# A change to a kernel

A Trainium2 kernel in raw Bass. Each change is traced through the code before it is run; then its result is given, and at the end why.

## The inputs

The reference program's inputs, by name, type and shape:

~~~text
x: float32 [8, 256, 128]
ctx_1024: float32 [8, 64, 128]
mask_BxSxS2_bk0: bool [8, 256, 64]
L0_xattn_ln1_g: float32 [128]
L0_xattn_ln1_b: float32 [128]
L0_xattn_ln2_g: float32 [128]
L0_xattn_ln2_b: float32 [128]
L0_xattn_ln3_g: float32 [128]
L0_xattn_ln3_b: float32 [128]
L0_xattn_a1_wq: float32 [128, 128]
L0_xattn_a1_wk: float32 [128, 128]
L0_xattn_a1_wv: float32 [128, 128]
L0_xattn_a1_wo: float32 [128, 128]
L0_xattn_a1_bo: float32 [128]
L0_xattn_a2_wq: float32 [128, 128]
L0_xattn_a2_wk: float32 [128, 128]
L0_xattn_a2_wv: float32 [128, 128]
L0_xattn_a2_wo: float32 [128, 128]
L0_xattn_a2_bo: float32 [128]
L0_xattn_ff_w1: float32 [128, 1024]
L0_xattn_ff_b1: float32 [1024]
L0_xattn_ff_w2: float32 [512, 128]
L0_xattn_ff_b2: float32 [128]
L0_xattn_d_q1: float32 [1]
L0_xattn_d_k1: float32 [1]
L0_xattn_d_v1: float32 [1]
L0_xattn_d_w1: float32 [1]
L0_xattn_d_q2: float32 [1]
L0_xattn_d_k2: float32 [1]
L0_xattn_d_v2: float32 [1]
L0_xattn_d_w2: float32 [1]
L1_xattn_qn_w: float32 [128]
L1_xattn_qn_b: float32 [128]
L1_xattn_cn_w: float32 [128]
L1_xattn_cn_b: float32 [128]
L1_xattn_n2_w: float32 [128]
L1_xattn_n2_b: float32 [128]
L1_xattn_q_w: float32 [128, 128]
L1_xattn_kv_w: float32 [128, 256]
L1_xattn_proj_w: float32 [128, 128]
L1_xattn_proj_b: float32 [128]
L1_xattn_fc1_w: float32 [128, 512]
L1_xattn_fc1_b: float32 [512]
L1_xattn_fc2_w: float32 [512, 128]
L1_xattn_fc2_b: float32 [128]
L2_xattn_W_qkv: float32 [384, 128]
L2_xattn_b_qkv: float32 [384]
L2_xattn_W_o: float32 [128, 128]
L2_xattn_b_o: float32 [128]
L2_xattn_ln_gamma: float32 [128]
L2_xattn_ln_beta: float32 [128]
L3_xattn_sa_wq: float32 [128, 128]
L3_xattn_sa_bq: float32 [128]
L3_xattn_sa_wk: float32 [128, 128]
L3_xattn_sa_bk: float32 [128]
L3_xattn_sa_wv: float32 [128, 128]
L3_xattn_sa_bv: float32 [128]
L3_xattn_sa_wo: float32 [128, 128]
L3_xattn_sa_bo: float32 [128]
L3_xattn_ca_wq: float32 [128, 128]
L3_xattn_ca_bq: float32 [128]
L3_xattn_ca_wk: float32 [128, 128]
L3_xattn_ca_bk: float32 [128]
L3_xattn_ca_wv: float32 [128, 128]
L3_xattn_ca_bv: float32 [128]
L3_xattn_ca_wo: float32 [128, 128]
L3_xattn_ca_bo: float32 [128]
L3_xattn_ln1_g: float32 [128]
L3_xattn_ln1_b: float32 [128]
L3_xattn_ln2_g: float32 [128]
L3_xattn_ln2_b: float32 [128]
L3_xattn_ln3_g: float32 [128]
L3_xattn_ln3_b: float32 [128]
L3_xattn_router_w: float32 [128, 8]
L3_xattn_router_b: float32 [8]
L3_xattn_e_w1: float32 [8, 128, 512]
L3_xattn_e_b1: float32 [8, 512]
L3_xattn_e_w2: float32 [8, 512, 128]
L3_xattn_e_b2: float32 [8, 128]
~~~

## The kernel

This version passes the check below. Parts that the changes do not touch are left out, as marked.

~~~python
from collections import Counter
from contextlib import ExitStack
import numpy as np
import concourse.bass as bass
from concourse import mybir
F32 = mybir.dt.float32
BF16 = mybir.dt.bfloat16
F16 = mybir.dt.float16
U8 = mybir.dt.uint8
I8 = mybir.dt.int8
ALU = mybir.AluOpType
ACT = mybir.ActivationFunctionType
AX = mybir.AxisListType
P = 128
NBATCH = 8
SEQ = 256
CTX = 64
D = 128
H = 16
DH = D // H
QUADS = 4
# ... lines 22 to 24 left out
SCALE = float(DH) ** -0.5
# ... lines 26 to 31 left out
NCHUNK = NBATCH * SEQ // CHUNK
class Attention:
    def __init__(self, name, over_self, causal=False, masked=False, norm="pre", bias=True):
        self.name, self.over_self, self.causal, self.masked = name, over_self, causal, masked
        self.norm, self.bias = norm, bias
        self.keys = SEQ if over_self else CTX
        self.last = 4
        self.lo, self.hi = 1, 3
        self.shape()
        self.units = NBATCH * self.per_batch
        self.steps = 2 * self.per_batch
        self.table, n, m, s = {}, 0, 0, 0
        for p in range(self.first, self.last + 1):
            for t in range(self.steps):
                for j, items in enumerate(self.rounds[t % self.per_batch]):
                    kinds = [kind[0] for kind, _ in items if 0 <= self.batch(p, t, kind[0]) < NBATCH]
                    if kinds:
                        self.table[p, t, j] = (n, m, s)
                        n, m = n + 1, m + sum(self.parts[kind] for kind in kinds)
                        s += bool(set(kinds) & set("QK")) and not self.quant
# ... lines 52 to 56 left out
    def batch(self, p, t, kind):
        return 2 * p + (t - self.delay.get(kind, 0)) // self.per_batch + self.ahead[kind]
# ... lines 59 to 63 left out
    def round(self, p, t, j):
        if t < 0:
            p, t = p - 1, t + self.steps
        if j >= len(self.rounds[t % self.per_batch]):
            return None
        if isinstance(p, int):
            at = self.table.get((p, t, j))
            return at and (self.ordinal(at[0]), *at[1:], at[0] % 2)
        at = self.table[self.lo, t, j]
        return (*(a + g * (p - self.lo) for a, g in zip(at, self.growth)), at[0] % 2)
    def rounds_before(self, p, t):
        if t < 0:
            p, t = p - 1, t + self.steps
        if isinstance(p, int):
            return 1 + self.ordinal(max((at[0] for key, at in self.table.items() if key < (p, t, 0)), default=-1))
        t = next(x for x in range(t, self.steps) if self.rounds[x % self.per_batch])
        return self.round(p, t, 0)[0]
# ... lines 81 to 106 left out
class QuantAttention(Attention):
    quant = True
    lag = 4
    ahead = {"Q": 1, "K": 1, "V": 1, "T": 2, "N": 2, "C": 1, "G": -1, "O": -1, "M": 0}
    parts = {"Q": 1, "K": 1, "V": 1, "T": 0, "G": 0}
    def shape(self):
        self.heads = UNIT // self.keys
        self.per_batch = 2 * H // self.heads
        if self.over_self:
# ... lines 116 to 121 stand in the diff
        if not self.over_self:
            self.delay["V"] = 1
        self.norm_step = 4 if self.over_self else 0
        self.norm_end = 5 if self.over_self else 0
        self.first = -1 if self.over_self else -2
class FloatAttention(Attention):
    quant = False
    heads = QUADS
    per_batch = QUADS
    ahead = {"Q": 1, "K": 1, "V": 1, "T": 2, "N": 2, "C": 1, "G": -2, "O": -1, "D": -2, "M": 0}
    delay = {}
    parts = {"Q": 0, "K": 1, "V": 0, "T": 0, "G": 0}
    def shape(self):
        q, q2 = (("Q0", 0), ("Q1", 256)), (("Q2", 0), ("Q3", 256))
        k, k2 = (("K0", 0), ("K1", 256)), (("K2", 0), ("K3", 256))
        v, g, turn = (("V", 0),), (("G", 0),), (("T", 0),)
# ... lines 138 to 174 left out
STEPS = ["q1", "k1", "v1", "w1", "q2", "k2", "v2", "w2"]
def counts(layer):
    if isinstance(layer, FeedForward):
        n = NCHUNK * layer.tiles
        c = dict(bn=NBATCH, stats=NBATCH, eps_added=NBATCH, rstd=NBATCH, z=NBATCH, x_based=NBATCH,
                 chunk_turned=NCHUNK, chunk_hT=NCHUNK, up=n, act=n, down=n if layer.experts > 1 else NCHUNK,
                 taken=NCHUNK * layer.experts)
        if layer.norm == "post":
            c["x_scaled"] = NBATCH
        if layer.gated:
            c["gated"] = n
        if layer.experts > 1:
            c.update(hT_part=2 * NCHUNK, u_hi=n // 4, split=n, chain=NCHUNK * layer.chain, routed=NCHUNK * 3, route_exp=NCHUNK * 2, logits=NCHUNK * 3)
        return c
    n = layer.units
    c = dict(round_done=layer.total[0], round_free=layer.total[0], part=layer.total[1], hi_part=layer.total[2],
             bn=NBATCH, stats=NBATCH, eps_added=NBATCH, rstd=NBATCH, z=NBATCH, x_based=NBATCH, context_out=NBATCH)
    if layer.norm == "post":
        c["x_scaled"] = NBATCH
    if layer.norm == "none":
        for name in ("bn", "stats", "eps_added"):
            del c[name]
    if layer.quant:
        c.update(scored=n, maxed=n, exped=n, raw_sum=n // 2, summed=n // 2, normed=n, turned=n, landed=n, valued=n,
# ... lines 199 to 205 stand in the diff
             exped=banks, valued=NBATCH * layer.value_steps, den_ready=NBATCH, context_ready=NBATCH)
    if layer.over_self:
        c["keyed"] = 4 * NBATCH
    else:
        c.update(staged=NBATCH, staged_v=NBATCH, ctx_done=6, ctx_hi=4, ctx_part=4, ctx_keyed=4, ctx_free=6)
        if layer.masked:
            c["staged_m"] = NBATCH
    return c
TOTAL, BASE = Counter(), []
for _layer in LAYERS:
    BASE.append(Counter(TOTAL))
    for _name, _count in counts(_layer).items():
# ... lines 218 to 228 left out
def live(index, count=NBATCH):
    return not isinstance(index, int) or 0 <= index < count
def wait(eng, sem, value):
    if not isinstance(value, int) or value > 0:
        eng.wait_ge(sem, value)
def wait_apart(eng, sem, value, order):
    eng.wait_ge(sem, value)
    if not isinstance(value, int):
        eng.sem_inc(order, 1)
def build(nc, ins, out):
    with ExitStack() as ctx:
        def sb(name, shape, dtype=F32):
            return ctx.enter_context(nc.sbuf_tensor("sb_" + name, shape, dtype))
        def bank(name, cols=512):
            return ctx.enter_context(nc.psum_tensor("ps_" + name, [P, cols], F32))
        X = sb("X", [P, NBATCH, 2, D])
# ... lines 245 to 251 left out
        inv_steps = sb("inv_steps", [P, len(STEPS)])
# ... lines 253 to 267 left out
        ctxT = sb("ctxT", [P, NBATCH, 2, CTX])
        ctx_rows = sb("ctx_rows", [P, 4, D])
        ctxN = sb("ctxN", [P, NBATCH, 2, CTX])
        mask_u8 = sb("mask_u8", [P, NBATCH, 2, CTX], U8)
        mask_b = sb("mask_b", [P, NBATCH, 2, CTX], BF16)
        maskT_u8 = sb("maskT_u8", [P, NBATCH, SEQ], U8)
        maskT_b = sb("maskT_b", [P, NBATCH, SEQ], BF16)
# ... lines 275 to 294 left out
        mask_in = sb("mask_in", [P, 2, 2, CTX], BF16)
        maskT_in = sb("maskT_in", [P, 2, SEQ], BF16)
        hi_part = sb("hi_part", [P, 2, 512], F16)
        QS = sb("QS", [P, 2, QUADS, SEQ], F16)
        KS = sb("KS", [P, 2, 512], F16)
        q8 = sb("q8", [P, 2, 512], I8)
# ... lines 301 to 308 left out
        VC16 = sb("VC16", [P, 2, H // 2, 32], F16)
# ... lines 310 to 337 left out
        SC = [bank("scores0", UNIT), bank("scores1", UNIT)]
        TP = [bank("turned0"), bank("turned1")]
        CO = bank("context")
        RD = bank("rounds")
        S = {n: ctx.enter_context(nc.semaphore("s_" + n)) for n in SEMAPHORES}
        loaded = {n: ctx.enter_context(nc.semaphore("s_load_" + n)) for n in LOAD_ORDER}
        dve_order = ctx.enter_context(nc.semaphore("s_dve_order"))
        pool_order = ctx.enter_context(nc.semaphore("s_pool_order"))
# ... lines 346 to 363 left out
        RDS = {True: [RD, RD], False: [RD, TP[1]]}
# ... lines 365 to 374 left out
        LOADS = {
# ... lines 376 to 380 left out
            "x_rest": [(X[:, 2:NBATCH, :, :], x_in[:, 2:NBATCH])],
# ... lines 382 to 395 left out
        N_LOADS = {k: 16 * len(v) for k, v in LOADS.items()}
# ... lines 397 to 399 left out
        def _(sp):
# ... lines 401 to 404 left out
            with sp.Fori(0, NBATCH // 2) as i:
# ... lines 406 to 409 left out
            sp.wait_ge(fin["stored"], 16 * NBATCH)
        @block.tensor
        def _(pe):
            def quant_scores(L, B, p, t):
                n, u, b = L.steps * p + t, t % L.per_batch, t // L.per_batch % 2
                if not live(n, L.units):
                    return
                wait(pe, S["exped"], B["exped"] + n - 1)
# ... lines 418 to 423 stand in the diff
                    group = slice(32 * (u % 4), 32 * (u % 4) + 32)
                    for h in (0, 512):
                        last = pe.matmul(dst[:, h:h + 512], QS[group, b, 0, tile:tile + P], KBD[group, b, h:h + 512],
                                         start=True, stop=True)
                else:
                    for g in range(2):
                        group = slice(64 * g, 64 * g + 64)
                        last = pe.matmul(dst[:, 512 * g:512 * g + 512], QS[group, b, 0, tile:tile + P],
                                         KBD[group, b, 0:8 * CTX], start=True, stop=True)
                last.then_inc(S["scored"], 1)
            def quant_turn(L, B, p, t):
                t -= L.lag
                n, ring = L.steps * p + t, t % 4
                if not live(n, L.units):
                    return
                made = "normed" if L.over_self else "rounded"
# ... lines 440 to 443 left out
                    last = pe.transpose(dst[:, P * k:P * k + P], E16[:, ring, P * k:P * k + P], ident16[:, :])
                last.then_inc(S["turned"], 1)
            def quant_values(L, B, p, t):
                t -= L.lag + 1
                n, u, b = L.steps * p + t, t % L.per_batch, t // L.per_batch % 2
                if not live(n, L.units):
                    return
# ... lines 451 to 456 stand in the diff
                        c = 256 * g + P * j
                        value = V16[:, b, j, 4 * g + u % 4, :] if L.over_self else VC16[:, b, 2 * g + j, :]
                        last = pe.matmul(CO[32 * g:32 * g + 32, at:at + P], value, src[:, c:c + P],
                                         start=(j == 0 and (u % 4 == 0 or not L.over_self)),
                                         stop=(j == 1 and (u % 4 == 3 or not L.over_self)), skip_group_check=True)
                last.then_inc(S["valued"], 1)
            def query_scores(L, B, p, t, k):
                n, u, b = L.steps * p + t, t % QUADS, t // QUADS % 2
                if not live(n, L.units):
                    return
                if u % 2 == 0 and k == 0:
                    wait(pe, S["round_free"], B["round_free"] + L.rounds_before(p, t - 2))
                if L.over_self and u % 2 == 0 and k == 0:
                    wait(pe, S["keyed"], B["keyed"] + 4 * L.batch(p, t, "M") + u + 2)
                if not L.over_self and u == 0 and k == 0:
                    wait(pe, S["staged"], B["staged"] + L.batch(p, t, "M") + 1)
                    if L.masked:
                        wait(pe, S["staged_m"], B["staged_m"] + L.batch(p, t, "M") + 1)
# ... lines 475 to 477 left out
                if not L.over_self:
                    for i in range(2):
                        last = pe.matmul(dst[:, 256 * i:256 * i + 256], QS[:, b, u, P * i:P * i + P],
                                         K_IN[:, b, 256 * u:256 * u + 256], start=(i == 0), stop=not L.masked,
                                         skip_group_check=True)
                    if L.masked:
                        last = pe.matmul(dst.rearrange("p (i g k) -> p i g k", i=2, g=4), ident_b[:, :],
                                         mask_in[:, b, :, None, :].to_broadcast([P, 2, 4, CTX]), start=False,
                                         stop=True, skip_group_check=True)
                else:
                    keys = KBD[:, b, UNIT * u:UNIT * u + UNIT].rearrange("p (g k) -> p g k", g=4)
                    i, heads, kn = (0, slice(0, 4), P) if k == 0 else (1, slice(2 * k - 2, 2 * k), SEQ)
                    view = dst.rearrange("p (g k) -> p g k", k=kn)
                    pe.matmul(view, QS[:, b, u, P * i:P * i + P], keys[:, heads, 0:kn], start=True, stop=False,
# ... lines 492 to 496 left out
            def turn_max(L, B, p, t):
                n, ring = L.steps * p + t - 1, (t - 1) % 2
                if not live(n, L.units):
# ... lines 500 to 508 left out
            def key_scores(L, B, p, t, k):
                n, u, b, ring = L.steps * p + t - 2, (t - 2) % QUADS, (t - 2) // QUADS % 2, (t - 2) % 2
                if not live(n, L.units):
# ... lines 512 to 514 left out
                q, less = QS[:, b, u, :], max_in[:, ring, :]
# ... lines 516 to 544 left out
            def values(L, B, p, t, kt):
                def products(value, ones, src, at, width, start, stop):
                    for g in range(4):
                        pe.matmul(CO[32 * g:32 * g + 32, at:at + width], value(g), src(g), start=start, stop=stop,
                                  skip_group_check=True)
                    for g in range(4):
                        last = pe.matmul(CO[32 * g:32 * g + 32, SEQ + at:SEQ + at + width], ones, src(g), start=False,
                                         stop=stop, skip_group_check=True)
                    return last
                if L.over_self:
# ... lines 555 to 559 left out
                    if u == 0 and kt == 0:
                        wait(pe, S["context_out"], B["context_out"] + L.batch(p, t - 3, "M"))
# ... lines 562 to 568 left out
                    last.then_inc(S["valued"], 1)
# ... lines 570 to 580 left out
                last.then_inc(S["valued"], 1)
# ... lines 582 to 592 left out
            def round_of(L, B, p, t, j):
                at = L.round(p, t, j)
# ... lines 595 to 598 left out
                wait(pe, S["round_free"], B["round_free"] + at[0] - (0 if L.quant or after_hT else 1))
                bank = RDS[L.quant][at[3]]
                items = [x for x in L.rounds[t % L.per_batch][j] if live(L.batch(p, t, x[0][0]))]
# ... lines 602 to 713 left out
            def experts(L, B):
# ... lines 715 to 718 left out
                def up(c, k):
                    n, e, at = L.tiles * c + k, k // 4, P * (k % 4)
# ... lines 721 to 728 left out
                def down(c, k):
# ... lines 730 to 733 left out
                    at = D * (k % 4)
# ... lines 735 to 801 left out
        def _(act):
            def hi(L, B, p, t, j):
                at = L.round(p, t, j)
                if at is None:
                    return
                items = [x for x in L.rounds[t % L.per_batch][j] if x[0][0] in "QK" and live(L.batch(p, t, x[0][0]))]
                if not items:
                    return
                r, _, _, h = at
                src = RDS[False][h]
                act.wait_ge(S["round_done"], B["round_done"] + r + 1)
                for kind, c in items:
                    which, quad, layer = "QK".index(kind[0]), int(kind[1]), STACKED.index(L.name)
# ... lines 815 to 819 left out
            def quant_exps(L, B, p, t):
                n, ring = L.steps * p + t, t % 4
                if not live(n, L.units):
# ... lines 823 to 825 left out
                used = "normed" if L.over_self else "rounded"
                wait(act, S[used], B[used] + n - 3)
                for h in range(L.heads if L.over_self else BIASED):
                    head = slice(L.keys * h, L.keys * h + L.keys)
# ... lines 830 to 832 left out
                if not L.over_self:
                    act.wait_ge(S["subbed"], B["subbed"] + n + 1)
                    rest = E[:, ring, CTX * BIASED:]
                    last = act.activation(rest, rest, ACT.Exp, scale=scale)
                last.then_inc(S["exped"], 1)
            def land_max(L, B, p, t):
                n, ring = L.steps * p + t - 1, (t - 1) % 2
                if not live(n, L.units):
# ... lines 841 to 843 left out
                act.activation(max_in[:, ring, :], TP[0][:, :].bitcast(BF16)[:, 0:SEQ], ACT.Copy)\
                   .then_inc(S["max_landed"], 1)
            def exps(L, B, p, t, banks):
                n, u, b = L.steps * p + t - 2, (t - 2) % QUADS, (t - 2) // QUADS % 2
                if not live(n, L.units):
                    return
                for k in banks:
                    act.wait_ge(S["scored_t"], B["scored_t"] + L.banks * n + k + 1)
                    if L.over_self:
                        dst = PT[:, (t - 2) % 2, 512 * k:512 * k + 512]
                        if k == 0:
                            wait(act, S["valued"], B["valued"] + n - 1)
                    else:
                        dst = PT[:, b, 512 * u:512 * u + 512]
                        if u == 0:
                            wait(act, S["valued"], B["valued"] + 2 * (L.batch(p, t - 2, "M") - 1))
                    act.activation(dst, SK[(L.banks * (t - 2) + k) % 2], ACT.Exp).then_inc(S["exped"], 1)
            def take_raw_context(L, B, p, t):
                batch, b = L.batch(p, t, "O"), L.batch(0, t, "O") % 2
                if t % QUADS != L.take_step or not live(batch):
                    return
                act.wait_ge(S["valued"], B["valued"] + L.value_steps * (batch + 1))
                act.activation(raw_context[:, b, :], CO[:, :], ACT.Copy).then_inc(S["context_out"], 1)
            def stage(L, B, p, t):
                batch, b = L.batch(p, t, "C"), L.batch(0, t, "C") % 2
                if t % QUADS == 2 and live(batch) and L.masked:
                    wait(act, S["scored_t"], B["scored_t"] + QUADS * (batch - 1))
                    act.activation(mask_in[:, b, :, :], mask_b[:, batch, :, :], ACT.Copy)
                    act.activation(maskT_in[:, b, :], maskT_b[:, batch, :], ACT.Copy).then_inc(S["staged_m"], 1)
                batch, b = L.batch(p, t, "M"), L.batch(0, t, "M") % 2
                if t % QUADS == 0 and live(batch):
                    wait(act, S["valued"], B["valued"] + 2 * (batch - 1))
                    if isinstance(batch, int) and batch == 0:
                        act.wait_ge(S["ctx_free"], B["ctx_free"] + 6)
                    act.activation(VC32[:, b, :, :], VCTX[:, batch, :, :], ACT.Copy).then_inc(S["staged_v"], 1)
# ... lines 879 to 886 left out
            def round_off(L, B, p, t):
                n, ring = L.steps * p + t - 2, (t - 2) % 4
                if not live(n, L.units) or L.over_self or not L.quant:
# ... lines 890 to 892 left out
                act.activation(E16[:, ring, :], E[:, ring, :], ACT.Copy, bias=HALF).then_inc(S["rounded"], 1)
            def quant_take_context(L, B, p, t):
                if (t - L.lag - 1) % L.per_batch:
                    return
                batch, b = L.batch(p, t, "O"), L.batch(0, t, "O") % 2
                if not live(batch):
                    return
# ... lines 900 to 910 stand in the diff
                    return
                def float_body(p):
                    for t in range(L.steps):
                        if L.over_self:
                            take_raw_context(L, B, p, t)
                            exps(L, B, p, t, [0])
                            hi(L, B, p, t - 1, 1)
# ... lines 918 to 930 left out
                wait(act, S["round_free"], B["round_free"])
                wait(act, S["turned"], B["turned"])
                wait(act, S["rounded"], B["rounded"])
# ... lines 934 to 949 left out
            def experts(L, B):
                banks = (*SQ, *SK)
                for s in ("scored_t", "valued"):
# ... lines 953 to 976 left out
        def _(dve):
# ... lines 978 to 1001 left out
            def quant_maxima(L, B, p, t):
                n, ring = L.steps * p + t, t % 4
                if not live(n, L.units):
# ... lines 1005 to 1012 left out
                if not L.over_self:
                    wait(dve, S["rounded"], B["rounded"] + n - 3)
                    dve.tensor_tensor(E[:, ring, CTX * BIASED:].rearrange("p (h k) -> p h k", k=CTX), src[:, BIASED:, :],
                                      neg_raw[:, ring, BIASED:, None].to_broadcast([P, H - BIASED, CTX]),
                                      ALU.subtract).then_inc(S["subbed"], 1)
            def maxima(L, B, p, t, banks):
                n, ring = L.steps * p + t, t % 2
                if not live(n, L.units):
# ... lines 1021 to 1023 left out
                for k in banks:
                    dve.wait_ge(S["scored"], B["scored"] + L.banks * n + k + 1)
                    src = SQ[(L.banks * t + k) % 2]
                    if not L.over_self:
                        dst, src = neg_quad[:, ring, :, :].rearrange("p i g -> p (i g)"), \
                            src.rearrange("p (h k) -> p h k", k=CTX)
                    elif k == 0:
# ... lines 1031 to 1034 left out
            def invert_sums(L, B, p, t):
                n, pair, ring = L.steps * p + t - 2, L.steps // 2 * p + (t - 2) // 2, slice((t - 2) % 4, (t - 2) % 4 + 2)
                if t % 2 or not live(n, L.units):
# ... lines 1038 to 1040 left out
                if not L.over_self:
                    dve.tensor_reduce(row_sum[:, ring, BIASED:], E[:, ring, CTX * BIASED:].rearrange(
                        "p r (h k) -> p r h k", k=CTX), AX.X, ALU.add).then_inc(S["row_summed"], 1)
                    dve.wait_ge(S["row_summed"], B["row_summed"] + pair + 1)
# ... lines 1045 to 1049 left out
            def take_context(L, B, p, t):
                batch, b = L.batch(p, t, "D"), L.batch(0, t, "D") % 2
                if t % QUADS or not live(batch):
# ... lines 1053 to 1058 left out
            def quant_land(L, B, p, t):
                t -= L.lag
                n, ring = L.steps * p + t, t % 2
                if not live(n, L.units):
                    return
                wait(dve, S["valued"], B["valued"] + n - 1)
# ... lines 1065 to 1067 left out
            def round_of(L, B, p, t, j):
                at = L.round(p, t, j)
                if at is None:
                    return
                r, m, s, h = at
                bank = RDS[L.quant][h]
                items = [x for x in L.rounds[t % L.per_batch][j] if live(L.batch(p, t, x[0][0]))]
                done = [0]
                def part(ins):
                    done[0] += 1
                    ins.then_inc(S["part"], 1)
                    dve.wait_ge(S["part"], B["part"] + m + done[0])
                dve.wait_ge(S["round_done"], B["round_done"] + r + 1)
                if not L.quant and any(kind[0] in "QK" for kind, _ in items):
                    dve.wait_ge(S["hi_part"], B["hi_part"] + s + 1)
                if L.quant and items[0][0] == "Q0":
                    int_items(L, B, bank, items, p, t, h, m).then_inc(S["round_free"], 1)
                    return
                for kind, c in items:
                    b, batch = L.batch(0, t, kind[0]) % 2, L.batch(p, t, kind[0])
                    if kind == "T":
                        dst, src = hT[:, b, :], bank[:, c:c + SEQ]
                        if L.norm == "none":
                            last = dve.tensor_copy(dst, src)
                        else:
                            last = dve.tensor_scalar(dst, src, col(L.name + "_g"), col(L.name + "_b"), ALU.mult, ALU.add)
                    elif kind == "G":
                        dve.wait_ge(S["x_based"], B["x_based"] + batch + 1)
# ... lines 1096 to 1114 stand in the diff
                which, quad, layer = "QK".index(kind[0]), int(kind[1]), STACKED.index(L.name)
                dst = KS[:, h, c:c + SEQ] if which else QS[:, b, quad, :]
                if which:
                    wait(dve, S["keyed"], B["keyed"] + 2 * (2 * batch + quad // 2))
                if not L.bias:
                    last = dve.tensor_tensor(dst, bank[:, c:c + SEQ], hi_part[:, h, c:c + SEQ], ALU.subtract)
                else:
                    last = dve.scalar_tensor_tensor(dst, bank[:, c:c + SEQ], stack_bias[:, layer, which, quad:quad + 1],
# ... lines 1123 to 1125 left out
                part(last)
                for g in range(2):
                    slot = SEQ * (4 * quad + g)
                    last = dve.tensor_scalar(KBD[:, b, slot:slot + SEQ], dst, in_quad[:, g:g + 1], None, ALU.mult)
                return last
            def value_item(L, bank, c0, b, h, part):
                n = SEQ if L.over_self else P
# ... lines 1133 to 1139 stand in the diff
                    dst = bass.AP(V16.tensor, V16[:, b, 0, 0, 0].offset, [V16.ap[0], [4 * 32, 8], [32 + DH, 4], [1, DH]])
                    return dve.tensor_copy(dst, src.rearrange("p (x i c) -> p x i c", i=4, c=DH))
                if L.over_self:
                    dst = V32[:, b, :, :, :].rearrange("p t (g i) c -> p t g i c", g=4)
                    src = src.rearrange("p (t g c) -> p t g c", t=2, g=4)
                    for t in range(2):
                        for i in range(4):
# ... lines 1147 to 1159 stand in the diff
                    wait(dve, S["scored_t"], B["scored_t"] + QUADS * (batch - 1))
                    if isinstance(batch, int) and batch == 0:
                        dve.wait_ge(S["ctx_keyed"], B["ctx_keyed"] + 4)
                        dve.wait_ge(S["ctx_free"], B["ctx_free"] + 4)
                    dve.tensor_copy(K_IN[:, b, :], KCTX[:, batch, :]).then_inc(S["staged"], 1)
            def context_keys(L, B):
                layer = STACKED.index(L.name)
                for i, src in enumerate((*SQ, *SK)):
# ... lines 1168 to 1178 left out
                    for g in range(2):
                        block = KCTX[:, :, CTX * (4 * i + g):CTX * (4 * i + g) + CTX]
                        last = dve.tensor_scalar(block, dst.rearrange("p (b k) -> p b k", b=NBATCH), in_quad[:, g:g + 1],
                                                 None, ALU.mult)
                    last.then_inc(S["ctx_free"], 1)
            def context_values(L, B):
                halves = [slice(0, CTX), slice(CTX, 2 * CTX)]
                bias = row(L.name + "_v").rearrange("p (g c) -> p g c", g=4) if L.bias else None
                dve.wait_ge(values_cleared, 1)
                for half, bank in enumerate((TP[0], CO)):
                    dve.wait_ge(S["ctx_done"], B["ctx_done"] + 5 + half)
                    for x in range(4):
                        dst = VCTX[:, 4 * half + x, :, :].rearrange("p (g j) c -> p g j c", g=4)
                        src = bank[:, P * x:P * x + P].rearrange("p (g c) -> p g c", g=4)
                        for i in range(4):
                            rows_, c = halves[i % 2], slice(DH * i, DH * i + DH)
                            if L.bias:
                                last = dve.tensor_tensor(dst[rows_, :, i // 2, c], src[rows_, :, c], bias[rows_, :, c],
                                                         ALU.add)
                            else:
                                last = dve.tensor_copy(dst[rows_, :, i // 2, c], src[rows_, :, c])
                    last.then_inc(S["ctx_free"], 1)
            def quant_step(L, p, t):
                i, o = LAYERS.index(L), t % L.per_batch
                B, batch, b = BASE[i], L.batch(p, t, "N"), L.batch(0, t, "N") % 2
                normed = live(batch) if L.name == "a1" else live(batch - 2, NBATCH - 2)
                NB = B
                if isinstance(batch, int) and NBATCH <= batch < NBATCH + 2:
                    normed, NB, batch = True, BASE[i + 1], batch - NBATCH
# ... lines 1208 to 1214 left out
                for j in range(len(L.rounds[t % L.per_batch])):
# ... lines 1216 to 1219 left out
            def attention(L, B, after):
                if L.quant:
                    L.run_quant(dve, quant_step)
                    return
                wait(dve, S["round_free"], B["round_free"])
                wait(dve, S["taken"], B["taken"])
                if not L.over_self:
                    for s in ("scored_t", "staged", "staged_v", "valued"):
                        wait(dve, S[s], B[s])
                def head(p, t):
                    if isinstance(p, int) and p == L.last and t == 0:
                        dve.wait_ge(S["round_free"], B["round_free"] + L.rounds_before(p, -2))
                        head_norms(*after)
                def float_body(p):
                    for t in range(L.steps):
                        batch, b = L.batch(p, t, "N"), L.batch(0, t, "N") % 2
                        norm = t % QUADS == L.norm_step and live(batch) and not (isinstance(batch, int) and batch < 2)
# ... lines 1237 to 1261 left out
            def feed_forward(L, B, after):
                wait(dve, S["round_free"], B["round_free"])
# ... lines 1264 to 1468 left out
            def setup_float(part):
                link, n = float_link, float_links
                if part == 0:
# ... lines 1472 to 1480 left out
                    for u in range(QUADS):
                        last = dve.memset(quad_ones[:, u, DH * u:DH * u + DH], 1.0)
                    link(last)
                    link(dve.memset(pair_ones[:, :, :], 0.0))
                    for i in range(4):
                        last = dve.memset(pair_ones[CTX * (i % 2):CTX * (i % 2) + CTX, i // 2, DH * i:DH * i + DH],
                                          1.0)
                    link(last)
                if part == 1:
# ... lines 1490 to 1495 left out
                if part == 2:
                    link(dve.tensor_copy(head_sel[:, :, :], max_rows[:, :, None].to_broadcast([P, QUADS, P])))
                    link(dve.tensor_copy(pair_sel[:, :, :].rearrange("p a (b k) -> p (a b) k", b=2),
                                         max_rows[:, :, None].to_broadcast([P, QUADS, CTX])))
# ... lines 1500 to 1508 left out
                if part == 3:
                    dve.wait_ge(setup_t, 1)
                    for i in range(2):
                        last = dve.tensor_scalar(ctxN[:, :, i, :], CO[:, :].rearrange("p (b k) -> p b k", b=NBATCH),
# ... lines 1513 to 1530 left out
        def _(pool):
            def inverse_std(B, batch, b, stats="stats", eps="eps_added", sems=S):
                wait_apart(pool, sems[stats], B[stats] + batch + 1, pool_order)
# ... lines 1534 to 1536 left out
            def base(L, B, batch, b):
                wait_apart(pool, S["z"], B["z"] + batch + 1, pool_order)
                x = X[:, batch, :, :]
                if L.norm == "post":
                    pool.tensor_tensor(x, z[:, b, :, :], row(L.name + "_g")[:, None, :].to_broadcast([P, 2, D]),
                                       ALU.mult).then_inc(S["x_scaled"], 1)
                    wait_apart(pool, S["x_scaled"], B["x_scaled"] + batch + 1, pool_order)
# ... lines 1544 to 1548 left out
            def split_max(L, B, p, t):
                n, ring = L.steps * p + t, t % 2
                if not live(n, L.units):
                    return
                wait_apart(pool, S["maxed"], B["maxed"] + L.banks * (n + 1), pool_order)
                if live(n - 2, L.units):
                    wait_apart(pool, S["max_turned"], B["max_turned"] + n - 1, pool_order)
                hi, lo = max_parts[:, ring, :, 0:QUADS], max_parts[:, ring, :, QUADS:2 * QUADS]
                pool.tensor_copy(hi, neg_quad[:, ring, :, :]).then_inc(S["max_hi"], 1)
                wait_apart(pool, S["max_hi"], B["max_hi"] + n + 1, pool_order)
                pool.tensor_tensor(lo, neg_quad[:, ring, :, :], hi, ALU.subtract).then_inc(S["max_split"], 1)
            def normalise(L, B, p, t):
                n, pair, ring = L.steps * p + t - 2, L.steps // 2 * p + (t - 2) // 2, (t - 2) % 4
                if not live(n, L.units):
                    return
                wait_apart(pool, S["summed"], B["summed"] + pair + 1, pool_order)
                if L.over_self:
                    if live(n - 4, L.units):
                        wait_apart(pool, S["turned"], B["turned"] + n - 3, pool_order)
# ... lines 1568 to 1570 left out
                else:
                    e = E[:, ring, :].rearrange("p (h k) -> p h k", h=H)
                    last = pool.tensor_tensor(e, e, inv_sum[:, ring, :, None].to_broadcast([P, H, CTX]), ALU.mult)
                last.then_inc(S["normed"], 1)
            def keys(L, B, p, t):
                if t % L.per_batch:
                    return
                batch, b = L.batch(p, t, "K"), L.batch(0, t, "K") % 2
# ... lines 1579 to 1585 stand in the diff
                                              slots[:, j:j + 1], 0.0, ALU.mult, ALU.add)
                last.then_inc(S["keyed"], 1)
            def context_keys(L, B):
                for i in range(QUADS):
                    pool.wait_ge(S["ctx_part"], B["ctx_part"] + i + 1)
                    for g in range(2, 4):
                        block = KCTX[:, :, CTX * (4 * i + g):CTX * (4 * i + g) + CTX]
                        last = pool.tensor_scalar(block, KS[:, i % 2, :].rearrange("p (b k) -> p b k", b=NBATCH),
                                                  in_quad[:, g:g + 1], 0.0, ALU.mult, ALU.add)
                    last.then_inc(S["ctx_keyed"], 1)
            def quad_keys(L, B, p, t):
# ... lines 1597 to 1599 left out
                at = L.round(p, t, j)
                if at is None or not live(L.batch(p, t, "K")):
                    return
                b = L.batch(0, t, "K") % 2
                for i, (kind, c) in enumerate(L.rounds[t % L.per_batch][j]):
                    wait_apart(pool, S["part"], B["part"] + at[1] + i + 1, pool_order)
                    for g in range(2, 4):
                        slot = SEQ * (4 * int(kind[1]) + g)
                        last = pool.tensor_scalar(KBD[:, b, slot:slot + SEQ], KS[:, at[3], c:c + SEQ],
# ... lines 1609 to 1618 left out
            def quant_step(L, p, t):
                i, o = LAYERS.index(L), t % L.per_batch
                B, batch, b = BASE[i], L.batch(p, t, "N"), L.batch(0, t, "N") % 2
                normed = live(batch) if L.name == "a1" else live(batch - 2, NBATCH - 2)
                NL, NB = L, B
                if isinstance(batch, int) and NBATCH <= batch < NBATCH + 2:
                    normed, NL, NB, batch = True, LAYERS[i + 1], BASE[i + 1], batch - NBATCH
# ... lines 1626 to 1631 left out
            def attention(L, B, after):
                if L.quant:
                    L.run_quant(pool, quant_step)
                    return
                def body(p):
                    for t in range(L.steps):
                        if isinstance(p, int) and p == L.last and t == 0:
                            head_norms(*after)
                        o = t % L.per_batch
                        batch, b = L.batch(p, t, "N"), L.batch(0, t, "N") % 2
                        headed = isinstance(batch, int) and batch < 2
                        if o == L.norm_step and live(batch) and not headed:
# ... lines 1644 to 1653 left out
                        if o == L.norm_end and live(batch) and not headed:
                            base(L, B, batch, b)
                L.run(pool, body)
            def setup_float():
# ... lines 1658 to 1670 left out
                pool.wait_ge(S["valued"], BASE[2]["valued"])
# ... lines 1672 to 1696 left out
            def split_weights(i):
# ... lines 1698 to 1700 left out
                parts, scaled = (up_parts, down_parts)[i % 2][:, i // 2, :], act_g[:, i % 2, :]
# ... lines 1702 to 1704 left out
                pool.tensor_scalar(parts[:, 0:FF], scaled, 1.0, 0.0, ALU.mult, ALU.add).then_inc(weights_split, 1)
                pool.wait_ge(weights_split, 3 * i + 2)
                pool.tensor_tensor(parts[:, FF:2 * FF], scaled, parts[:, 0:FF], ALU.subtract).then_inc(weights_split, 1)
            def experts(L, B):
                pool.sem_inc(fin["scaled"], 2)
                def route_exp(c, src, dst, at):
                    pool.wait_ge(S["chain"], B["chain"] + L.chain * c + at)
# ... lines 1712 to 1736 left out
def kernel(**inputs):
# ... lines 1738 to 1740 left out
    def stack(weight, over_self):
        if over_self:
            parts = weight.reshape(-1, 4, QUADS, DH).transpose(0, 2, 1, 3).reshape(-1, QUADS, 32)
        else:
            parts = weight.reshape(-1, QUADS, 32)
# ... lines 1746 to 1751 left out
    square.update(x1_v=kv[:, D:], x1_o=a[L1 + "proj_w"], x2_v=qkv[2 * D:].T, x2_o=a[L2 + "W_o"].T,
                  sa_v=a[L3 + "sa_wv"], sa_o=a[L3 + "sa_wo"], ca_v=a[L3 + "ca_wv"], ca_o=a[L3 + "ca_wo"])
# ... lines 1754 to 1799 left out
    for name, value in data.items():
        value = np.ascontiguousarray(value)
        arrays["in_" + name] = value
        ins[name] = nc.dram_tensor("in_" + name, value.shape, mybir.dt.from_np(value.dtype), kind="ExternalInput").ap()
# ... lines 1804 to 1806 left out
~~~

## The check

Each version is built for the chip and then run in the instruction-level simulator with its race detector on. The run must end, and the outputs must be finite and agree with the reference within bounds. A version can fail by a data race, a semaphore race, a deadlock, NaN or inf, wrong values, a read of memory that it has not written, or a refusal by the build. The simulator fills memory that was never written with NaN and refuses most reads of bytes that still belong to an earlier tile.

## Change 1, to the kernel above

~~~diff
--- before.py
+++ after.py
@@ -116,6 +116,7 @@
             self.rounds = [[(("Q0", 0), ("K0", 256))], [], [], [], [], [(("V", 0),)], [(("G", 0),)], [(("T", 0),)]]
         else:
             self.last, self.lo, self.hi = 5, 2, 3
+            self.parts = {"Q": 0, "K": 1, "V": 0, "T": 0, "G": 0}
             self.ahead = dict(self.ahead, V=0)
             self.rounds = [[(("Q0", 0), ("K0", 256)), (("V", 0),)], [(("G", 0), ("T", 256))]]
         self.delay = {"O": self.lag + 1, "G": self.lag + (2 if self.over_self else 1)}
@@ -199,7 +200,7 @@
                  keyed=NBATCH)
         c["raw_max"] = n
         if not layer.over_self:
-            c.update(subbed=n, row_summed=n // 2, rounded=n)
+            c.update(subbed=n, row_summed=n // 2, rounded=n, q_cast=NBATCH, v_cast=NBATCH)
         return c
     banks = n * layer.banks
     c.update(scored=banks, maxed=banks, max_hi=n, max_split=n, max_turned=n, max_landed=n, scored_t=banks,
@@ -418,6 +419,8 @@
                 if u == 0:
                     wait(pe, S["round_free"], B["round_free"] + L.rounds_before(p, t))
                     wait(pe, S["keyed"], B["keyed"] + L.batch(p, t, "M") + 1)
+                    if not L.over_self:
+                        wait(pe, S["q_cast"], B["q_cast"] + L.batch(p, t, "M") + 1)
                 tile = P * (u // 4 if L.over_self else u)
                 dst = SC[t % 2]
                 if L.over_self:
@@ -451,6 +454,8 @@
                 wait(pe, S["landed"], B["landed"] + n + 1)
                 if u == 0:
                     wait(pe, S["context_out"], B["context_out"] + L.batch(p, t, "M"))
+                    if not L.over_self:
+                        wait(pe, S["v_cast"], B["v_cast"] + L.batch(p, t, "M") + 1)
                 src, at = PT16[:, t % 2, :], P * (u // 4 if L.over_self else u)
                 for j in range(2):
                     for g in range(4):
@@ -900,11 +905,31 @@
                 act.wait_ge(S["valued"], B["valued"] + L.per_batch * (batch + 1))
                 scale = out_scale[:, 0:1] if L.name == "a1" else out_scale[:, 1:2]
                 act.activation(context[:, b, :], CO[:, 0:SEQ], ACT.Copy, scale=scale).then_inc(S["context_out"], 1)
+            def cross_casts(L, B, p, t):
+                at = L.round(p, t, 0)
+                batch, b = L.batch(p, t, "Q"), L.batch(0, t, "Q") % 2
+                if live(batch):
+                    act.wait_ge(S["round_free"], B["round_free"] + at[0] + 1)
+                    act.activation(QS[:, b, 0, :], q8[:, at[3], 0:SEQ], ACT.Copy).then_inc(S["q_cast"], 1)
+                at = L.round(p, t, 1)
+                batch, b = L.batch(p, t, "V"), L.batch(0, t, "V") % 2
+                if live(batch):
+                    act.wait_ge(S["round_free"], B["round_free"] + at[0] + 1)
+                    wait(act, S["valued"], B["valued"] + L.per_batch * (batch - 1))
+                    src = q8[:, at[3], 0:P].rearrange("p (g m a c) -> p g m a c", g=4, m=2, a=2)
+                    for i in range(2):
+                        rows_ = slice(CTX * i, CTX * i + CTX)
+                        half = VC16[rows_, b, 0, DH * i:DH * i + DH]
+                        dst = bass.AP(half.tensor, half.offset, [half.ap[0], [64, 4], [48, 2], [1, DH]])
+                        last = act.activation(dst, src[rows_, :, :, i, :], ACT.Copy)
+                    last.then_inc(S["v_cast"], 1)
             def quant_step(L, p, t):
                 B = BASE[LAYERS.index(L)]
                 quant_take_context(L, B, p, t)
                 quant_exps(L, B, p, t)
                 round_off(L, B, p, t)
+                if not L.over_self and t % L.per_batch == 0:
+                    cross_casts(L, B, p, t)
             def attention(L, B):
                 if L.quant:
                     L.run_quant(act, quant_step)
@@ -1096,19 +1121,27 @@
                         x = X[:, batch, :, :]
                         last = dve.tensor_tensor(x, bank[:, c:c + SEQ].rearrange("p (t d) -> p t d", t=2), x, ALU.add)
                     elif kind == "V":
-                        wait(dve, S["valued"], B["valued"] + L.per_batch * (batch - 1))
+                        if L.quant and not L.over_self:
+                            wait(dve, S["q_cast"], B["q_cast"] + min(batch + 2, NBATCH))
+                        else:
+                            wait(dve, S["valued"], B["valued"] + L.per_batch * (batch - 1))
                         last = value_item(L, bank, c, b, h, part)
                     else:
                         last = stack_item(L, B, bank, kind, batch, c, b, h, part)
                 last.then_inc(S["round_free"], 1)
             def int_items(L, B, bank, items, p, t, h, m):
-                for kind, c in items:
+                for kind, c in items if L.over_self else items[::-1]:
                     i = STEPS.index(kind[0].lower() + L.name[1])
                     nk = SEQ if kind == "Q0" or L.over_self else CTX
                     if kind == "K0":
                         wait(dve, S["keyed"], B["keyed"] + L.batch(p, t, "K"))
-                    dve.tensor_scalar(q8[:, h, c:c + nk], bank[:, c:c + nk], inv_steps[:, i:i + 1], None, ALU.mult)\
-                       .then_inc(S["part"], 1)
+                    elif not L.over_self:
+                        wait(dve, S["v_cast"], B["v_cast"] + L.batch(p, t, "Q") - 2)
+                    last = dve.tensor_scalar(q8[:, h, c:c + nk], bank[:, c:c + nk], inv_steps[:, i:i + 1], None, ALU.mult)
+                    if kind == "K0" or L.over_self:
+                        last.then_inc(S["part"], 1)
+                if not L.over_self:
+                    return last
                 dve.wait_ge(S["part"], B["part"] + m + 1)
                 return dve.tensor_copy(QS[:, L.batch(0, t, "Q") % 2, 0, :], q8[:, h, 0:SEQ])
             def stack_item(L, B, bank, kind, batch, c, b, h, part):
@@ -1133,7 +1166,10 @@
                 src = bank[:, c0:c0 + n]
                 if L.quant:
                     i = STEPS.index("v" + L.name[1])
-                    part(dve.tensor_scalar(q8[:, h, c0:c0 + n], src, inv_steps[:, i:i + 1], None, ALU.mult))
+                    last = dve.tensor_scalar(q8[:, h, c0:c0 + n], src, inv_steps[:, i:i + 1], None, ALU.mult)
+                    if not L.over_self:
+                        return last
+                    part(last)
                     src = q8[:, h, c0:c0 + n]
                 bias = row(L.name + "_v").rearrange("p (g c) -> p g c", g=4) if L.bias else None
                 if L.over_self and L.quant:
@@ -1147,13 +1183,6 @@
                             c = slice(DH * i, DH * i + DH)
                             last = dve.tensor_tensor(dst[:, t, :, i, c], src[:, t, :, c], bias[:, :, c], ALU.add)
                     return last
-                src = src.rearrange("p (g m a c) -> p g m a c", g=4, m=2, a=2)
-                for i in range(2):
-                    rows_ = slice(CTX * i, CTX * i + CTX)
-                    half = VC16[rows_, b, 0, DH * i:DH * i + DH]
-                    dst = bass.AP(half.tensor, half.offset, [half.ap[0], [64, 4], [48, 2], [1, DH]])
-                    last = dve.tensor_copy(dst, src[rows_, :, :, i, :])
-                return last
             def stage_keys(L, B, p, t):
                 batch, b = L.batch(p, t, "C"), L.batch(0, t, "C") % 2
                 if t % QUADS == 2 and live(batch):
@@ -1579,7 +1608,7 @@
                 if not live(batch):
                     return
                 at, nk = L.round(p, t, 0), L.keys
-                wait_apart(pool, S["part"], B["part"] + at[1] + 2, pool_order)
+                wait_apart(pool, S["part"], B["part"] + at[1] + (2 if L.over_self else 1), pool_order)
                 slots = in_quad if L.over_self else in_half
                 for j in range(slots.shape[-1]):
                     last = pool.tensor_scalar(KBD[:, b, nk * j:nk * j + nk], q8[:, at[3], SEQ:SEQ + nk],
~~~

### Trace

1. Hunks in order.
- 116: cross quant layer gets `parts` with only K = 1.
- 199: new semaphores `q_cast`, `v_cast`, NBATCH each.
- 418: PE `quant_scores` waits `q_cast` ≥ M+1 at u == 0.
- 451: PE `quant_values` waits `v_cast` ≥ M+1 at u == 0.
- 900: ACT `cross_casts` copies `q8` to `QS` and `VC16`, at even t.
- 1096: DVE V item waits `q_cast` ≥ min(batch+2, NBATCH) instead of `valued`.
- `int_items`: order K0 then Q0; Q0 waits `v_cast` ≥ Q−2; no `QS` copy; only K0 increments `part`.
- 1133, 1147: `value_item` returns after the `q8` write; the `VC16` copy is gone.
- 1579: Pool `keys` waits `part` ≥ at[1]+1.

2. Schedule of the cross layer. `per_batch` = 2 (two entries in `rounds`), `steps` = 4, `first` = −2, `last` = 5. With global step s = 4p+t: Q and K batch = s//2+1, V batch = (s−1)//2 (delay 1, ahead 0), G batch = (s−5)//2−1, T batch = s//2+2. At s = 2k, round 0 is QK(k+1) and round 1 is V(k−1). Round ordinals: T0 (s=−3) 0; QK0 (s=−2) 1; T1 2; QK1 (s=0) 3; T2 4; QK2 (s=2) 5; V0 6; T3 7; QK3 8; V1 9; T4 10; QK4 11; V2 12; s=7 13; QK5 14; V3 15; s=9 16; QK6 17; V4 18; s=11 19; QK7 (s=12) 20; V5 21; G3 22; V6 (s=14) 23; G4 24; V7 (s=16) 25. The slot h is the ordinal mod 2. So QK0,1,2 use 1; QK3..7 use 0,1,0,1,0; V0..5 use 0,1,0,1,0,1; V6 and V7 both use 1. `L.ordinal` is left out. If the pass p = 2 (`lo`, `hi` = 2, 3) is dynamic, it has zero offset from the table. For the two rounds at even t, `round` returns None only where the batch is not live, and `at` is read only under `live`.

3. `min(batch + 2, NBATCH)` with a symbolic batch? The V item also runs for p = 2. `run_quant` is left out, so whether p is a register there is not visible. If `batch` is symbolic, Python's `min` needs a truth value from a comparison of an expression. Elsewhere the code guards comparisons with `isinstance(batch, int)`, and `round` has a non-int branch using `growth`, so symbolic p exists for some layers. What the builder does on such a comparison is not printed, and the Trainium skill does not say. With lo = 2 and hi = 3 the range is a single trip, V batches 3 and 4, where batch+2 is 5 or 6, the right choice either way if the call yields its first argument. This stays an open build risk.

4. `part` counts. One increment per live QK round matches `parts`. Pool waits at[1]+1, which is that round's K0 write. Pool reads `q8[:, h, 256:320]`; the next K0 write waits `keyed` ≥ K batch, so the earlier read is done.

5. `q8` Q region, DVE writes against ACT reads. Q(b) is written after `v_cast` ≥ b−2, i.e. the cast of V(b−3), issued at the step after which... precisely: V(b−3) is cast at s = 2(b−2), in the same `cross_casts` as and after Q(b−1). Q3 (slot 0) waits `v_cast` ≥ 1: V0 (slot 0) has been read. Q4 (slot 1) waits ≥ 2: V1 (slot 1) read. Q7 waits ≥ 5: V4 (slot 0). These close. V(v) waits `q_cast` ≥ v+2: V1 (slot 1) needs Q2 (slot 1) read, ≥ 3 holds; V5 waits 7+... min(7,8) = 7 covers Q6 (slot 1). V0 in slot 0 has no earlier cross-layer user.

6. The first trips. Q0, Q1, Q2 all use slot 1, columns 0:256. Their waits are `v_cast` ≥ B + (−2), B + (−1), B + 0. With B["v_cast"] = 0 for the only layer holding this name, `wait` skips all three. So what orders DVE's write of Q1 into `q8[:, 1, 0:SEQ]` after ACT's read of Q0 from it? DVE waits `round_done` for PE's QK1 round, and `keyed` ≥ 1 (Pool). PE at s = 0: `quant_scores` for n = 0, u = 0 waits `q_cast` ≥ 1. If it is issued before `round_of` within the step, QK1's `round_done` follows the cast of Q0. The PE step order is left out; the wait `rounds_before(p, t)` in scores counts only rounds of earlier steps, which fits scores coming first but does not prove it. At s = 2, scores wait `q_cast` ≥ 2, covering Q1 before QK2 in the same manner. Step 5's wording is corrected here: only the slot matches quoted there matter.

7. The last trips. V6 and V7 both use slot 1, columns 0:128. V6 waits `q_cast` ≥ 8, and V5 also used slot 1 (ordinal 21). ACT casts Q7 at s = 12 before V5 in the same call, so `q_cast` = 8 says nothing about the read of V5. Any indirect edge? DVE's V6 write waits `round_done` ≥ 24, PE's round at s = 14. PE waits before it: `quant_values` with t−5: at s = 13, n = 8, batch 4, `v_cast` ≥ 5, which covers V4 only; V5 needs ≥ 6 at s = 15. `quant_scores` at s = 14 waits `exped` ≥ 13, the exp of n = 12, issued on ACT at s = 12 before `cross_casts`; at n = 14 the count 13 means units 0..12. `quant_turn` at s = 14 handles n = 10; `rounded` of n = 10 comes at s = 12, also before `cross_casts`. On DVE, `quant_maxima` at s = 14 waits `rounded` ≥ 11, again n = 10. `context_out` at s = 13 waits ≥ 4: O batch = (s−5)//2−1, taken at odd s, batch 3 at s = 13. That ACT instruction is issued after the V5 cast of s = 12. PE `quant_values` at s = 13 waits `context_out` ≥ 4, precisely this one, and PE's round at s = 14 follows. The Trainium skill ("PSUM — Partial Sum Buffer") calls ScalarE's queue strict FIFO, so an edge through a later ACT instruction exists. V7 at s = 16 likewise: s = 15 waits `context_out` ≥ 5 and `v_cast` ≥ 6; the take at s = 15 follows the V6 cast of s = 14. `invert_sums` adds more, through its unseen waits. The edge relies on in-order completion on ACT.

8. `QS` write-after-read. ACT writes Q(k+1) at s = 2k into buffer b, last read by scores of units 2k−2, 2k−1. `quant_exps` for n = 2k precedes it and waits `subbed` ≥ n+1, downstream of `scored` for n; matmuls complete in order. At s = −2 the `round_free` wait stands in the place the old DVE copy had.

9. `VC16`: the `valued` ≥ 2(batch−1) wait moved with the copy. Deadlock? ACT at s = 2k waits `valued` ≥ 2k−4, units up to 2k−5, issued by PE at s = 2k. It needs `landed`, `turned` of n ≤ 2k−5 (rounded at s−3) and `v_cast` ≥ k−2, all earlier. DVE's V waits on `q_cast` of the previous step pair, and Q waits on `v_cast` likewise. No cycle forms.

10. Operands: ACT Copy from int8 SBUF to fp16, partitions 0 or 64 on both sides, three free dims. The values are exact integers.

11. Weighing. The steady state closes by direct waits. The ends close only indirectly: Q1 over Q0 through PE's `q_cast` wait, V6 over V5 through `context_out` ≥ M in `quant_values`. The riskiest access is the V6/V7 rewrite of `q8` slot 1, closed by that line. Residual risks are a race at those ends and the `min` call. A pass is the likeliest single outcome.

Verdict before the run: it passes the check (chance of passing: 56 in 100).

### Result

The version passed the check. It also gave the right result on a Trainium2 chip.

## Why change 1 passed

A near version deadlocked:

~~~text
DeadlockException: Deadlock detected!
simulate(): machine quiescent with 23 timeline(s) still parked — deadlock:
  core 0 I-10973: parked on SemWait { wait: SyncWait { sync_type: semaphore, id: 126, ant_name: Some("s_v_cast"), wait_mode: sem_ge_imm, wait_value: Some(1), wait_reg: None }, receive_overhead_ns: 7 }
  core 0 I-1373: parked on SemWait { wait: SyncWait { sync_type: semaphore, id: 101, ant_name: Some("s_round_free"), wait_mode: sem_ge_imm, wait_value: Some(37), wait_reg: None }, receive_overhead_ns: 29 }
[cut]
~~~

From that version to this one:

~~~diff
--- before.py
+++ after.py
@@ -1123,5 +1123,5 @@
                     elif kind == "V":
                         if L.quant and not L.over_self:
-                            wait(dve, S["q_cast"], B["q_cast"] + batch + 1)
+                            wait(dve, S["q_cast"], B["q_cast"] + min(batch + 2, NBATCH))
                         else:
                             wait(dve, S["valued"], B["valued"] + L.per_batch * (batch - 1))
@@ -1137,5 +1137,5 @@
                         wait(dve, S["keyed"], B["keyed"] + L.batch(p, t, "K"))
                     elif not L.over_self:
-                        wait(dve, S["v_cast"], B["v_cast"] + L.batch(p, t, "Q") - 1)
+                        wait(dve, S["v_cast"], B["v_cast"] + L.batch(p, t, "Q") - 2)
                     last = dve.tensor_scalar(q8[:, h, c:c + nk], bank[:, c:c + nk], inv_steps[:, i:i + 1], None, ALU.mult)
                     if kind == "K0" or L.over_self:
~~~

The weakest place is `q8`, which VectorE rewrites while ScalarE reads the earlier contents. Each guard must name a cast whose input VectorE has already written, because both engines run their streams in order.

At global step s = 2k, VectorE writes Q(k+1), then V(k−1), and `cross_casts` copies them in that order. `wait(dve, S["v_cast"], B["v_cast"] + L.batch(p, t, "Q") - 2)` asks for k−1 casts, ending with V(k−2) from step s−2.

The near version's `- 1` asked for k, which includes V(k−1) of the same step. That cast waits on `round_free` of round 1, and VectorE frees round 1 only after the blocked round 0. The cycle first closes at s = 2: Q2 needs `v_cast` ≥ 1 before V0 is written. The message shows I-10973 parked on `s_v_cast` at value 1, which is that VectorE wait: the only other wait on `v_cast`, TensorE's at s = 5, lies behind TensorE's `round_free` wait for round 1 of s = 2. I-1373 on `s_round_free` at 37 is likely an engine stuck behind it. The rule comes from the code.

The other line, `min(batch + 2, NBATCH)`, holds V(v) until Q(v+1) is read; V1 follows Q2 in slot 1. The cap matters for V7, which would otherwise wait for 9 of 8 increments. Whether `batch + 1` alone races was not run.

V6 overwrites V5's slot. TensorE's `context_out` ≥ 4 wait at s = 13 covers this, through a ScalarE copy issued after the V5 cast.

The trace in hindsight. Steps 5, 7 and 9 decided it: both new VectorE waits name casts of an earlier step, so no cycle forms.

Step 5 holds, "V0 in slot 0 has no earlier cross-layer user" included: QK0 to QK2 use slot 1. Only "V5 waits 7+..." is garbled; the value is min(7, 8) = 7. Step 6's "Step 5's wording is corrected here" corrects nothing.

Steps 2, 3 and 6 rested on left-out lines: `L.ordinal`, `run_quant`, and TensorE's order within a step. The result settles that the `min` call builds, and that the detector found no race at Q1 over Q0 or at V6/V7 in slot 1.

To carry over. When a copy out of a shared staging buffer moves to another engine, number the steps and check that each new write-after-read wait names a copy whose own input the waiting engine has already produced. Also check that the wait value on the last trips does not exceed the semaphore's total.
